# A change to a kernel

A Trainium2 kernel in Tile. Each change is traced through the code before it is run; then its result is given, and at the end why.

## The inputs

From the reference program:

~~~python
kernel_name = 'mk_perceiver_d1_seqx_r4_3a2d67'
~~~

The reference program's inputs, by name, type and shape:

~~~text
x: float32 [64, 64, 256]
ctx_1024: float32 [64, 256, 256]
L0_xattn_Wq: float32 [256, 256]
L0_xattn_bq: float32 [256]
L0_xattn_Wk: float32 [256, 256]
L0_xattn_bk: float32 [256]
L0_xattn_Wv: float32 [256, 256]
L0_xattn_bv: float32 [256]
L0_xattn_Wo: float32 [256, 256]
L0_xattn_bo: float32 [256]
L0_attn_w_qkv: float32 [256, 768]
L0_attn_b_qkv: float32 [768]
L0_attn_w_out: float32 [256, 256]
L0_attn_b_out: float32 [256]
L0_ffn_w_gate: float32 [1024, 256]
L0_ffn_w_up: float32 [1024, 256]
L0_ffn_w_down: float32 [256, 1024]
~~~

## The kernel

This version passes the check below. Lines that stand in the diff are not repeated here, as marked.

~~~python
from contextlib import ExitStack
import concourse.bass as bass
import concourse.tile as tile
from concourse import mybir
from concourse._compat import with_exitstack
F32 = mybir.dt.float32
BF16 = mybir.dt.bfloat16
AF = mybir.ActivationFunctionType
ALU = mybir.AluOpType
AX = mybir.AxisListType
PSUM = bass.MemoryType.PSUM
P = 128
D = 256
H = 16
E = D // H
KC = D // P
NJ = P // (2 * E)
B = 64
T = 64
S = 256
SC = S // P
G = 8
NG = B // G
NT = G * T
NI = NT // P
# ... lines 26 to 32 stand in the diff
def tile_perceiver(ctx: ExitStack, tc: tile.TileContext, a: dict, out: bass.AP):
    nc = tc.nc
    order = ctx.enter_context(ExitStack())
    const = ctx.enter_context(tc.tile_pool(name="const", bufs=1))
    io = ctx.enter_context(tc.tile_pool(name="io", bufs=3))
    act = ctx.enter_context(tc.tile_pool(name="act", bufs=2))
    att = ctx.enter_context(tc.tile_pool(name="att", bufs=2))
    small = ctx.enter_context(tc.tile_pool(name="small", bufs=4))
    ps_sc = ctx.enter_context(tc.tile_pool(name="ps_sc", bufs=1, space=PSUM))
    ps_mm = ctx.enter_context(tc.tile_pool(name="ps_mm", bufs=4, space=PSUM))
    def mm_tile(name, dtype=F32):
        return ps_mm.tile([P, 512 if dtype == F32 else 1024], dtype, tag="mm", name=name)
    def constant(name, dtype=F32, eng=None):
        src = a[name]
        t = const.tile(list(src.shape), dtype, name=name)
        (eng or nc.scalar).dma_start(t, src)
        return t
    def load_x(g):
        t = io.tile([P, NI, D], F32, tag="x", name=f"x_{g}", bufs=4)
        nc.sync.dma_start(t, a["x"][g])
        return t
    def load_ctx(bp):
        t = io.tile([P, KC, 2 * S], F32, tag="cT", name=f"cT_{bp}", bufs=2)
        nc.sync.dma_start(t, a["ctx"][bp])
        return t
    cTs = {0: load_ctx(0)}
    wT = {n: constant("w" + n, eng=nc.sync) for n in "kv"}
    bkc = constant("bk_c")
    xs = {0: load_x(0)}
    ident = constant("ident")
    wT["q"] = constant("wq", eng=nc.sync)
# ... lines 64 to 71 stand in the diff
    bvc, bv2c = constant("bv_c"), constant("bv2_c")
    brow = att.tile([P, 2, D], F32, tag="PT", name="brow")
    for i, name in enumerate(("bo_r", "bo2_r")):
        nc.scalar.dma_start(brow[:, i, :], a[name])
    xs[1] = load_x(1)
    wqkv = constant("wqkv", eng=nc.sync)
    wout = constant("wout", eng=nc.sync)
    ident16 = const.tile([P, P], BF16, name="ident16")
# ... lines 80 to 87 stand in the diff
    nc.gpsimd.memset(ones, 1.0)
    def query_bias(col, name):
        t = const.tile([P, KC, 2], F32, name=name)
        for hg in range(KC):
            nc.vector.tensor_scalar(t[:, hg, :], qpar, col[:, hg:hg + 1], None, ALU.mult)
        return t
    bqm, bqm2 = query_bias(bqc, "bqm"), query_bias(bqkc, "bqm2")
    def out_bias(w, vcol, brow, name):
        rep = att.tile([P, KC, P], F32, tag="PS", name=f"rep_{name}")
        nc.vector.tensor_copy(rep, vcol.unsqueeze(2).to_broadcast([P, KC, P]))
        pm = mm_tile(f"ob_{name}")
        for kc in range(KC):
            nc.tensor.matmul(pm[:, 0:D], rep[:, kc, :], w[:, kc, :], start=(kc == 0),
                             stop=(kc == KC - 1))
# ... lines 102 to 114 stand in the diff
        flat = raw.rearrange("p c d -> p (c d)")
        part = small.tile([P, 1], F32, tag="wpart", name=f"wpart_{name}")
        nc.vector.tensor_reduce(part, flat, AX.X, ALU.add, apply_absolute_value=True)
        total = mm_tile(f"wtotal_{name}")
        nc.tensor.matmul(total[:, 0:1], ones, part, start=True, stop=True)
        unit = const.tile([P, 1], F32, name=f"unit_{name}")
        nc.vector.tensor_scalar(unit, total[:, 0:1], 1.0 / (P * ni * no), EPS, ALU.mult, ALU.max)
        scale = small.tile([P, 1], F32, tag="wscale", name=f"wscale_{name}")
        nc.vector.reciprocal(scale, unit)
        nc.vector.tensor_scalar(flat, flat, scale, MAGIC, ALU.mult, ALU.add)
        nc.vector.tensor_scalar(flat, flat, MAGIC + 1.0, MAGIC - 1.0, ALU.min, ALU.max)
        t = const.tile([P, ni, no], BF16, name=f"wq_{name}")
        nc.gpsimd.tensor_scalar(t.rearrange("p c d -> p (c d)"), flat, MAGIC, None, ALU.subtract)
        return t, unit
    def ln_stats(src, name, mv, tiles):
        for i in tiles:
            st = small.tile([P, 6], F32, tag="st", name=f"st_{name}_{i}")
            nc.vector.bn_stats(st, src[:, i, :])
            nc.vector.bn_aggr(mv[:, i, :], st)
    def ln_rstd(mv, name):
        var = small.tile([P, NI], F32, tag="var", name=f"var_{name}")
        nc.gpsimd.tensor_scalar(var, mv[:, :, 1], EPS, None, ALU.add)
        y = small.tile([P, NI], F32, tag="rstd", name=f"rstd_{name}")
        nc.gpsimd.tensor_tensor(y, var, mhalf, ALU.pow)
        t = small.tile([P, NI], F32, tag="newton", name=f"newton_{name}")
        nc.gpsimd.tensor_tensor(t, y, y, ALU.mult)
# ... lines 141 to 155 stand in the diff
    def transposed(src, name, t, kc):
        pt = mm_tile(f"tp_{name}_{kc}")
        for i in range(NI):
            nc.tensor.transpose(pt[:, i * P:(i + 1) * P], src[:, i, kc * P:(kc + 1) * P], ident)
        nc.scalar.copy(t[:, kc, :], pt)
    def features(w, c0, src, name):
        pm = mm_tile(name)
        for kc in range(KC):
            nc.tensor.matmul(pm, w[:, kc, c0:c0 + P], src[:, kc, :], start=(kc == 0),
                             stop=(kc == KC - 1))
        return pm
    def queries(w, bias, xnT, name, qm, hg):
        pm = features(w, hg * P, xnT, f"q_{name}_{hg}")
        for h in range(2):
            nc.scalar.activation(qm[:, hg, :, h, :], pm.rearrange("p (b q) -> p b q", q=T),
                                 AF.Identity, bias=bias[:, hg, h:h + 1], scale=qpar[:, h:h + 1])
    def keys(w, c0, bias, src, name, kT, hg):
        pm = features(w, c0 + hg * P, src, f"k_{name}_{hg}")
        nc.scalar.activation(kT[:, hg, :], pm, AF.Identity, bias=bias)
    def values(w, c0, src, name, v, i0):
        pm = mm_tile(f"v_{name}_{i0}")
        for i in range(2):
            for kc in range(KC):
                nc.tensor.matmul(pm[:, i * D:(i + 1) * D],
                                 src[:, kc, (i0 + i) * P:(i0 + i + 1) * P],
                                 w[:, kc, c0:c0 + D], start=(kc == 0), stop=(kc == KC - 1))
        nc.scalar.copy(v[:, i0:i0 + 2, :], pm.rearrange("p (i d) -> p i d", d=D))
    def add_projected(w, yT, xg, name, i):
        pm = mm_tile(f"o_{name}_{i}")
        for kc in range(KC):
            nc.tensor.matmul(pm[:, 0:D], yT[:, kc, i * P:(i + 1) * P], w[:, kc, :], start=(kc == 0),
                             stop=(kc == KC - 1))
        later.append((0.5, lambda: nc.vector.tensor_tensor(xg[:, i, :], pm[:, 0:D], xg[:, i, :],
                                                           ALU.add)))
# ... lines 190 to 244 stand in the diff
        for hg in range(KC):
            for c in range(SC):
# ... lines 247 to 253 stand in the diff
                nc.tensor.matmul(av[2 * E * j:2 * E * (j + 1), D + hg * P:D + (hg + 1) * P],
                                 ones[:, 0:2 * E], pS[:, j, hg, :], start=True, stop=True)
        a4 = av.rearrange("p (c h q) -> p c h q", h=2, q=T)
        t = small.tile([P, 2 * KC, T], F32, tag="keep", name=f"keep_{n}", bufs=2)
        nc.scalar.activation(t, a4[:, :, 0, :], AF.Copy, scale=par[:, 0:1])
        later.append((1.4, lambda: cross_out(n, a4, t, yT)))
    def cross_out(n, a4, t, yT):
# ... lines 261 to 267 stand in the diff
        nm = f"s{g}"
        d, s, pTs = {}, {}, {}
        def add_cross(i):
            if not i:
                d["mv"] = moments(nm)
            add_projected(wT["o"], yTa, xg, f"a{g}", i)
            later_stats(xg, nm, d["mv"], (i,))
# ... lines 275 to 281 stand in the diff
            transposed(d["xn"], nm, d["xnT"], kc)
        def query(hg):
            if not hg:
                d["qm"] = act.tile([P, KC, G, 2, T], F32, tag="sqm", name=f"sqm_{g}", bufs=1)
            queries(wqkv, bqm2, d["xnT"], nm, d["qm"], hg)
        def key(hg):
            if not hg:
                d["kT"] = act.tile([P, KC, NT], F32, tag="skT", name=f"skT_{g}", bufs=1)
            keys(wqkv, D, bqkc[:, KC + hg:KC + hg + 1], d["xnT"], nm, d["kT"], hg)
        def value(i0):
            if not i0:
                d["v"] = act.tile([P, NI, D], F32, tag="sv", name=f"sv_{g}", bufs=1)
            values(wqkv, 2 * D, d["xnT"], nm, d["v"], i0)
        def scores(hg, j0):
            scs = [mm_tile(f"ssc_{g}_{hg}_{j0 + i}") for i in range(2)]
            for b in range(G):
                for h in range(2):
                    for i in range(2):
                        r = slice(2 * E * (j0 + i), 2 * E * (j0 + i + 1))
                        nc.tensor.matmul(scs[i][h * T:(h + 1) * T, b * T:(b + 1) * T],
                                         d["qm"][r, hg, b, h, :], d["kT"][r, hg, b * T:(b + 1) * T],
                                         start=True, stop=True)
            for i in range(2):
                later.append((1.4, lambda i=i: masked(hg, j0 + i, scs[i])))
        def masked(hg, j, sc):
            k = f"{nm}_{hg}_{j}"
            t = s[hg, j] = att.tile([P, G, T], F32, tag="s", name=f"s_{k}", bufs=4)
            nc.vector.tensor_tensor(t, sc.rearrange("p (b k) -> p b k", k=T),
                                    causal.unsqueeze(1).to_broadcast([P, G, T]), ALU.add)
            mx = small.tile([P, G], F32, tag="smax", name=f"smax_{k}")
            nc.vector.tensor_reduce(mx, t, AX.X, ALU.max)
            nc.gpsimd.tensor_tensor(t, t, mx.unsqueeze(2).to_broadcast([P, G, T]), ALU.subtract)
        def exps(hg, j0):
            for j in (j0, j0 + 1):
                nc.scalar.activation(s[hg, j], s[hg, j], AF.Exp)
        def normalise(hg, j0):
            for j in (j0, j0 + 1):
                later.append((0.85, lambda j=j: divided(hg, j)))
        def divided(hg, j):
            t = s[hg, j]
            tot = small.tile([P, G], F32, tag="stot", name=f"stot_{nm}_{hg}_{j}")
            nc.vector.reduce_sum(tot, t, axis=AX.X)
            nc.vector.reciprocal(tot, tot)
            nc.gpsimd.tensor_tensor(t, t, tot.unsqueeze(2).to_broadcast([P, G, T]), ALU.mult)
        def transpose(hg, j0):
            for j in (j0, j0 + 1):
                t = s.pop((hg, j))
                pt = mm_tile(f"stp_{g}_{hg}_{j}")
                for bp in range(G // 2):
                    nc.tensor.transpose(pt[:, bp * P:(bp + 1) * P],
                                        t[:, 2 * bp:2 * bp + 2, :].rearrange("p b k -> p (b k)"),
                                        ident)
                pT = pTs[hg, j] = att.tile([P, G // 2, P], F32, tag="spT", name=f"spT_{g}_{hg}_{j}",
                                           bufs=4)
                nc.scalar.copy(pT.rearrange("p b n -> p (b n)"), pt)
        def product(hg):
            if not hg:
                d["yT"] = act.tile([P, KC, NT], F32, tag="yT", name=f"yT_{nm}", bufs=3)
            av = [mm_tile(f"sav_{g}_{hg}_{bl}") for bl in range(2)]
            for bp in range(G // 2):
                for bl in range(2):
                    r = slice(bl * T, (bl + 1) * T)
                    for j in range(NJ):
                        d0 = hg * P + 2 * E * j
                        nc.tensor.matmul(av[bl][2 * E * j:2 * E * (j + 1), bp * P:(bp + 1) * P],
                                         d["v"][r, bp, d0:d0 + 2 * E], pTs[hg, j][r, bp, :], start=True,
                                         stop=True)
            for bl in range(2):
                a4 = av[bl].rearrange("p (bp h q) -> p bp h q", h=2, q=T)
                t = small.tile([P, G // 2, T], F32, tag="skeep", name=f"skeep_{g}_{hg}_{bl}", bufs=2)
                nc.scalar.activation(t, a4[:, :, 0, :], AF.Copy, scale=par[:, 0:1])
                later.append((0.5, lambda bl=bl, a4=a4, t=t: keep(hg, bl, a4, t)))
        def keep(hg, bl, a4, t):
            y4 = d["yT"][:, hg, :].rearrange("p (bp bl q) -> p bp bl q", bl=2, q=T)
            nc.vector.scalar_tensor_tensor(y4[:, :, bl, :], a4[:, :, 1, :], par[:, 1:2], t, ALU.mult,
                                           ALU.add)
        def add_self(i):
            if not i:
# ... lines 360 to 380 stand in the diff
        nc.vector.tensor_reduce(amax, src, AX.X, ALU.max, apply_absolute_value=True)
        nc.vector.tensor_scalar(amax, amax, EPS, None, ALU.max)
        scale = small.tile([P, k], F32, tag=f"qscale{k}", name=f"qscale_{name}")
        nc.vector.reciprocal(scale, amax)
        nc.vector.tensor_scalar(scale, scale, 127.0, None, ALU.mult)
        unit = small.tile([P, k], F32, tag=f"qunit{k}", name=f"qunit_{name}")
        nc.vector.tensor_scalar(unit, amax, 1.0 / 127.0, None, ALU.mult)
        return scale, unit
    def ffn(g, xg):
# ... lines 390 to 411 stand in the diff
                for kc in range(KC):
                    o = (i * KC + kc) * P
                    nc.tensor.transpose(pt[:, o:o + P], d["q"][:, i, kc * P:(kc + 1) * P], ident16)
            qT = d["qT"] = act.tile([P, NI, KC, P], BF16, tag="qT", name=f"qT_{nm}", bufs=1)
            nc.scalar.copy(qT.rearrange("p i k n -> p (i k n)"), pt)
        def gate_up(i, n0):
            gate, up = mm_tile(f"gate_{nm}_{i}_{n0}"), mm_tile(f"up_{nm}_{i}_{n0}")
            for w, pm in ((wg, gate), (wu, up)):
                for kc in range(KC):
                    nc.tensor.matmul(pm, d["qT"][:, i, kc, :], w[:, kc, n0:n0 + 512],
# ... lines 422 to 442 stand in the diff
                nc.tensor.transpose(pt[:, k * P:(k + 1) * P], hqs[i][:, k * P:(k + 1) * P], ident16)
            t = hqs[i] = act.tile([P, FC, P], BF16, tag="hqT", name=f"hqT_{nm}_{i}")
            nc.scalar.copy(t.rearrange("p k n -> p (k n)"), pt)
        def down(i):
            pm = mm_tile(f"down_{nm}_{i}")
            for k in range(FC):
                nc.tensor.matmul(pm[:, 0:D], hqs[i][:, k, :], wd[:, k, :], start=(k == 0),
                                 stop=(k == FC - 1))
            later.append((0.5, lambda: nc.vector.scalar_tensor_tensor(
                xg[:, i, :], pm[:, 0:D], units[i], xg[:, i, :], ALU.mult, ALU.add)))
        def first_half(i):
            if i >= 2 and i - 2 < NI:
                round_hidden(i - 2)
            if i < NI:
                gate_up(i, 0)
            if i >= 3:
                down(i - 3)
        def second_half(i):
            if i < NI:
                gate_up(i, 512)
            if 0 < i <= NI:
                later.append((2.1, lambda: scale_hidden(i - 1)))
            if i >= 2:
# ... lines 466 to 478 stand in the diff
    ready = [0, 0]
    place = [0]
    later = []
    owner = [None]
    def flush(us=1e9):
        while later and us > 0:
            t, f = later.pop(0)
            us -= t
            f()
    def run(k):
        if any(o == k for o in owner[1:]):
            flush()
            del owner[1:]
        _, _, f = streams[k].pop(0)
        had = len(later)
        f()
        if len(later) > had:
# ... lines 496 to 512 stand in the diff
            run(k)
            flush()
    def begin(k, steps):
        if not streams[k]:
            ready[k] = place[0]
        streams[k] += steps
        count[k] = len(steps)
    mvs = {}
    qms, kTs, vs, yTs = {}, {}, {}, {}
    def prepare(g):
        nm = f"a{g}"
        mv = moments(nm)
        for i0 in range(0, NI, 2):
            later_stats(xs[g], nm, mv, (i0, i0 + 1))
# ... lines 527 to 533 stand in the diff
            transposed(xn, nm, xnT, kc)
        qms[g] = act.tile([P, KC, G, 2, T], F32, tag="qm", name=f"qm_{g}")
        yTs[g] = act.tile([P, KC, NT], F32, tag="yT", name=f"yT_a{g}", bufs=3)
        yield
        for hg in range(KC):
            queries(wT["q"], bqm, xnT, nm, qms[g], hg)
            if g:
                add_bias(xs[g], bo_r, 2 * hg)
            yield
    def project(bp, half):
        if half == 0:
            kTs[bp] = att.tile([P, KC, 2 * S], F32, tag="kT", name=f"kT_{bp}")
        if half < 2:
            keys(wT["k"], 0, bkc[:, half:half + 1], cTs[bp], f"a{bp}", kTs[bp], half)
        if half == 2:
            vs[bp] = att.tile([P, 2 * SC, D], F32, tag="v", name=f"v_{bp}")
        if half >= 2:
            values(wT["v"], 0, cTs[bp], f"a{bp}", vs[bp], 2 * (half - 2))
        if half == 3 and bp + 2 < B // 2:
            cTs[bp + 2] = load_ctx(bp + 2)
    order.enter_context(tc.manual_schedule(engines={
        mybir.EngineType.PE, mybir.EngineType.Activation, mybir.EngineType.DVE,
        mybir.EngineType.Pool}))
    first = prepare(0)
    for _ in range(3):
        next(first)
        flush()
    for half in range(4):
# ... lines 562 to 598 stand in the diff
                    run(1)
            if g:
                xs[g + 1] = load_x(g + 1)
            ahead = prepare(g + 1)
        if n == 0:
            bo2_r = out_bias(wout, bv2c, brow[:, 1, :], "bo_r2")
        elif n == 1:
            for i0 in range(0, NI, 2):
                add_bias(xs[0], bo_r, i0)
        elif n == 2:
            wg, g_unit = load_quantised("gate", KC, FF, nc.sync)
        elif n == 4:
# ... lines 611 to 627 stand in the diff
    def tiles(w):
        return w.reshape(w.shape[0] // P, P, w.shape[1]).transpose(1, 0, 2)
    def column(v):
        return v.reshape(-1, P).T
    def row(v):
        return np.broadcast_to(v, (P, v.shape[0]))
# ... lines 634 to 641 stand in the diff
        "ctx": f("ctx_1024").reshape(B // 2, 2 * S, KC, P).transpose(0, 3, 2, 1),
# ... lines 643 to 650 stand in the diff
        "bqk_c": column(bqkv[:2 * D]), "bv2_c": column(bqkv[2 * D:]),
        "bo2_r": row(f("L0_attn_b_out")),
        "wqkv": tiles(f("L0_attn_w_qkv")), "wout": tiles(f("L0_attn_w_out")),
        "wgate": tiles(f("L0_ffn_w_gate").T), "wup": tiles(f("L0_ffn_w_up").T),
        "wdown": tiles(f("L0_ffn_w_down").T),
    }
    for n in "qkvo":
        r["w" + n] = tiles(f("L0_xattn_W" + n).T)
    return {k: np.ascontiguousarray(v) for k, v in r.items()}
def kernel(**inputs):
    import concourse.bacc as _bacc
    import concourse.tile as _tile
    from concourse import mybir as _mybir
    from concourse.bass_utils import run_bass_kernel_spmd as _run
    nc = _bacc.Bacc("TRN2", target_bir_lowering=False, num_devices=1)
    arrays, args = {}, {}
    for name, arr in _layouts(inputs).items():
        arrays[f"in_{name}_dram"] = arr
        args[name] = nc.dram_tensor(f"in_{name}_dram", arr.shape, _mybir.dt.from_np(arr.dtype),
                                    kind="ExternalInput").ap()
    out = nc.dram_tensor("out_0_dram", (NG, P, NI, D), F32, kind="ExternalOutput").ap()
    with _tile.TileContext(nc) as tc:
        tile_perceiver(tc, args, out)
    r = _run(nc, [arrays], core_ids=[0])
    got = r.results[0]["out_0_dram"].reshape(NG, P, NI, D)
    return got.transpose(0, 2, 1, 3).reshape(B, T, D)
~~~

## The check

Each version is built for the chip and then run in the instruction-level simulator with its race detector on. The run must end, and the outputs must be finite and agree with the reference within bounds. A version can fail by a data race, a semaphore race, a deadlock, NaN or inf, wrong values, a read of memory that it has not written, or a refusal by the build. The simulator fills memory that was never written with NaN and refuses most reads of bytes that still belong to an earlier tile. Tile gives a tile its slot at its first write; tiles of one tag take their slots in the order in which the code first writes them, while other ready work may be reordered; a deadlock over slots is found when the kernel is built. The race detector takes semaphore waits and drains, with what follows from them, as order. Queue order serves between TensorE's matmuls and transposes, except in the row-tile case below; on another engine it does not order a compute instruction's write after an earlier compute instruction's read, whatever the distance. It also counts as data races, when nothing orders them, two engines on one PSUM bank and 32-partition quadrant, reads included; two matmuls from different row tiles of one tiling mode into one bank and quadrant; and two Pool instructions in which different Q7 cores both read or both write the same 16 partitions, the cores being counted from each operand's start partition. A wait on an engine's compute instruction covers its earlier compute instructions. Most reads of SBUF or PSUM bytes last written under another tensor's name are refused, padding included.

## Change 1, to the kernel above

~~~diff
--- before.py
+++ after.py
@@ -26,7 +26,6 @@
 FF = 1024
 FC = FF // P
 MAGIC = 12582912.0
-NQ = 2 * T // 32
 NEG = -3.0e38
 EPS = 1e-5
 @with_exitstack
@@ -64,8 +63,8 @@
     par = constant("par")
     qpar = constant("qpar")
     bqc, bqkc = constant("bq_c"), constant("bqk_c")
-    mask = constant("mask")
-    term = constant("term")
+    bqc, bqkc = constant("bq_c"), constant("bqk_c")
+    sel = constant("sel", BF16)
     cTs[1] = load_ctx(1)
     wT["o"] = constant("wo", eng=nc.sync)
     causal = constant("causal")
@@ -80,8 +79,6 @@
     nc.vector.tensor_copy(ident16, ident)
     magic = const.tile([P, 1], F32, name="magic")
     nc.gpsimd.memset(magic, MAGIC)
-    unmagic = const.tile([P, 1], F32, name="unmagic")
-    nc.gpsimd.memset(unmagic, -MAGIC)
     mhalf = const.tile([P, NI], F32, name="mhalf")
     nc.gpsimd.memset(mhalf, -0.5)
     ones = const.tile([P, P], F32, name="ones")
@@ -102,13 +99,11 @@
         t = const.tile([P, D], F32, name=name)
         nc.vector.tensor_tensor(t, pm[:, 0:D], brow, ALU.add)
         return t
-    ones16 = const.tile([P, P], BF16, name="ones16")
-    nc.gpsimd.memset(ones16, 1.0)
-    m3s = []
+    msl = []
     for i in range(2):
-        t = const.tile([P, NJ, 4, KC * NQ], F32, name=f"m3_{i}")
+        t = const.tile([P, NJ, 32], BF16, name=f"msl_{i}")
         nc.gpsimd.memset(t, 0.0)
-        m3s.append(t)
+        msl.append(t)
     def load_quantised(name, ni, no, eng):
         raw = att.tile([P, ni, no], F32, tag="PT", name=f"wffn_{name}")
         eng.dma_start(raw, a["w" + name])
@@ -141,15 +136,12 @@
         nc.gpsimd.tensor_tensor(t, t, var, ALU.mult)
         nc.gpsimd.tensor_scalar(t, t, -0.5, 1.5, ALU.mult, ALU.add)
         nc.gpsimd.tensor_tensor(y, y, t, ALU.mult)
-        b = small.tile([P, NI], F32, tag="shift", name=f"shift_{name}")
-        nc.gpsimd.tensor_tensor(b, y, mv[:, :, 0], ALU.mult)
-        nc.gpsimd.tensor_scalar(b, b, -1.0, None, ALU.mult)
-        return y, b
-    def ln_apply(src, y, b, name):
-        xn = act.tile([P, NI, D], F32, tag="xn", name=f"xn_{name}")
+        return y
+    def ln_apply(src, mv, y, name):
+        xn = act.tile([P, NI, D], F32, tag="xn", name=f"xn_{name}", bufs=2)
         for i in range(NI):
-            nc.scalar.activation(xn[:, i, :], src[:, i, :], AF.Identity, bias=b[:, i:i + 1],
-                                 scale=y[:, i:i + 1])
+            nc.vector.tensor_scalar(xn[:, i, :], src[:, i, :], mv[:, i, 0:1], y[:, i:i + 1],
+                                    ALU.subtract, ALU.mult)
         return xn
     def moments(name):
         return small.tile([P, NI, 2], F32, tag="mv", name=f"mv_{name}")
@@ -190,55 +182,53 @@
     def add_bias(xg, bias, i0):
         nc.gpsimd.tensor_tensor(xg[:, i0:i0 + 2, :], xg[:, i0:i0 + 2, :],
                                 bias.unsqueeze(1).to_broadcast([P, 2, D]), ALU.add)
-    def scores(n, qm, kT):
-        sc = ps_sc.tile([P, NJ, SC, KC, P], F32, tag="sc", name=f"sc_{n}")
+    def scores_max(n, qm, kT):
+        sc = ps_sc.tile([P, NJ, 512], F32, tag="sc", name=f"sc_{n}")
         b, k0 = n % G, (n % 2) * S
         for hg in range(KC):
+            for j in range(NJ):
+                r = slice(2 * E * j, 2 * E * (j + 1))
+                nc.tensor.matmul(sc[:, j, hg * S:(hg + 1) * S],
+                                 qm[r, hg, b, :, :].rearrange("p h q -> p (h q)"),
+                                 kT[r, hg, k0:k0 + S], start=True, stop=True)
+        nm = small.tile([P, NJ, KC], F32, tag="nm", name=f"nm_{n}")
+        nc.vector.tensor_reduce(nm, sc.rearrange("p j (c s) -> p j c s", s=S), AX.X, ALU.max,
+                                negate=True)
+        ms = msl[n % 2]
+        nc.vector.tensor_copy(ms[:, :, 0:KC], nm)
+        nc.vector.tensor_tensor(nm, nm, ms[:, :, 0:KC], ALU.subtract)
+        nc.vector.tensor_copy(ms[:, :, KC:2 * KC], nm)
+        nc.vector.tensor_tensor(ms[:, :, 2 * KC:3 * KC], nm, ms[:, :, KC:2 * KC], ALU.subtract)
+        return ms
+    def max_rows(n, ms):
+        pt = mm_tile(f"mtp_{n}", BF16)
+        nc.tensor.transpose(pt[:, 0:P], ms.rearrange("p j s -> p (j s)"), ident16)
+        mT = small.tile([P, P], BF16, tag="mT", name=f"mT_{n}", bufs=2)
+        nc.scalar.copy(mT, pt[:, 0:P])
+        return mT
+    def probabilities(n, qm, kT, mT):
+        b, k0 = n % G, (n % 2) * S
+        sc = ps_sc.tile([P, NJ, 512], F32, tag="sc", name=f"scT_{n}")
+        for hg in range(KC):
+            for j in range(NJ):
+                r = slice(2 * E * j, 2 * E * (j + 1))
+                nc.tensor.matmul(sc[:, j, hg * S:(hg + 1) * S], sel[r, hg, :],
+                                 mT[r, :].unsqueeze(1).to_broadcast([2 * E, SC, P]),
+                                 start=True, stop=False, skip_group_check=True)
             for c in range(SC):
                 for j in range(NJ):
                     r = slice(2 * E * j, 2 * E * (j + 1))
-                    nc.tensor.matmul(sc[:, j, c, hg, :], kT[r, hg, k0 + c * P:k0 + (c + 1) * P],
+                    o = hg * S + c * P
+                    nc.tensor.matmul(sc[:, j, o:o + P], kT[r, hg, k0 + c * P:k0 + (c + 1) * P],
                                      qm[r, hg, b, :, :].rearrange("p h q -> p (h q)"),
-                                     start=not (hg or c), stop=False, skip_group_check=True)
-        tm = small.tile([P, NJ, SC, KC * NQ], F32, tag="tm", name=f"tm_{n}", bufs=2)
-        nc.vector.tensor_reduce(tm.rearrange("p j c m -> p (j c m)"),
-                                sc.rearrange("p j c g (b i) -> p (j c g b) i", i=32), AX.X, ALU.max,
-                                apply_transpose=True)
-        m3 = m3s[n % 2]
-        nc.vector.tensor_tensor(m3[:, :, 0:3, :],
-                                tm[:, :, 0:1, :].to_broadcast([P, NJ, 3, KC * NQ]),
-                                tm[:, :, 1:2, :].to_broadcast([P, NJ, 3, KC * NQ]), ALU.max)
-        return sc, m3
-    def max_rows(n, m3):
-        pt = mm_tile(f"mtp_{n}")
-        nc.tensor.transpose(pt[:, 0:P], m3.rearrange("p j t m -> p (j t m)"), ident)
-        x = small.tile([P, 32], F32, tag="mx", name=f"mx_{n}", bufs=2)
-        for k in range(2):
-            t = small.tile([P, 32], BF16, tag="mt", name=f"mt_{n}_{k}")
-            if not k:
-                for o in (x, t):
-                    nc.vector.tensor_reduce(o, pt[:, 0:P].rearrange("p (r i) -> p i r", i=32), AX.X,
-                                            ALU.max, negate=True)
-            else:
-                nc.vector.tensor_copy(t, x)
-            nc.vector.scalar_tensor_tensor(x, t, term[:, k:k + 1], x, ALU.mult, ALU.add)
-        mr = small.tile([P, KC * NQ, 32], BF16, tag="mr", name=f"mr_{n}", bufs=2)
-        nc.vector.tensor_tensor(mr, x.unsqueeze(1).to_broadcast([P, KC * NQ, 32]),
-                                mask.unsqueeze(2).to_broadcast([P, KC * NQ, 32]), ALU.mult)
-        return mr
-    def probabilities(n, sc, mr):
-        for j in range(NJ):
-            r = slice(2 * E * j, 2 * E * (j + 1))
-            nc.tensor.matmul(sc[:, j].rearrange("p c g q -> p (c g q)"), ones16[r, :],
-                             mr[r].rearrange("p m i -> p (m i)").unsqueeze(1)
-                             .to_broadcast([2 * E, SC, KC * P]),
-                             start=False, stop=True, skip_group_check=True)
-        pT = att.tile([P, NJ, SC, KC, P], F32, tag="PT", name=f"PT_{n}")
+                                     start=False, stop=True, skip_group_check=True)
+        pT = att.tile([P, NJ, KC, SC, P], F32, tag="PT", name=f"PT_{n}")
         pS = att.tile([P, NJ, KC, P], F32, tag="PS", name=f"PS_{n}")
         for j in range(0, NJ, 2):
-            nc.scalar.activation(pT[:, j:j + 2].rearrange("p j c g q -> p j (c g q)"),
-                                 sc[:, j:j + 2].rearrange("p j c g q -> p j (c g q)"), AF.Exp)
-            nc.gpsimd.tensor_tensor(pS[:, j:j + 2], pT[:, j:j + 2, 0], pT[:, j:j + 2, 1], ALU.add)
+            nc.scalar.activation(pT[:, j:j + 2].rearrange("p j c k n -> p j (c k n)"), sc[:, j:j + 2, :],
+                                 AF.Exp)
+            nc.gpsimd.tensor_tensor(pS[:, j:j + 2], pT[:, j:j + 2, :, 0, :], pT[:, j:j + 2, :, 1, :],
+                                    ALU.add)
         return pT, pS
     def cross_av(n, pT, pS, v, yT):
         av = mm_tile(f"av_{n}")
@@ -247,7 +237,7 @@
                 for j in range(NJ):
                     d0 = hg * P + 2 * E * j
                     nc.tensor.matmul(av[2 * E * j:2 * E * (j + 1), hg * P:(hg + 1) * P],
-                                     v[:, (n % 2) * SC + c, d0:d0 + 2 * E], pT[:, j, c, hg, :],
+                                     v[:, (n % 2) * SC + c, d0:d0 + 2 * E], pT[:, j, hg, c, :],
                                      start=(c == 0), stop=(c == SC - 1))
         for hg in range(KC):
             for j in range(NJ):
@@ -261,7 +251,7 @@
         nc.vector.scalar_tensor_tensor(t, a4[:, :, 1, :], par[:, 1:2], t, ALU.mult, ALU.add)
         nc.vector.reciprocal(t[:, KC:, :], t[:, KC:, :])
         b = n % G
-        nc.gpsimd.tensor_tensor(yT[:, :, b * T:(b + 1) * T], t[:, 0:KC, :], t[:, KC:, :], ALU.mult)
+        nc.vector.tensor_tensor(yT[:, :, b * T:(b + 1) * T], t[:, 0:KC, :], t[:, KC:, :], ALU.mult)
     def later_stats(src, name, mv, tiles):
         later.append((0.6 * len(tiles), lambda: ln_stats(src, name, mv, tiles)))
     def self_attention(g, xg, yTa):
@@ -275,7 +265,7 @@
         def root():
             d["y"] = ln_rstd(d["mv"], nm)
         def norm():
-            d["xn"] = ln_apply(xg, *d["y"], nm)
+            d["xn"] = ln_apply(xg, d["mv"], d["y"], nm)
         def turn(kc):
             if not kc:
                 d["xnT"] = act.tile([P, KC, NT], F32, tag="xnT", name=f"xnT_{nm}")
@@ -360,21 +350,21 @@
                 mvs[g] = moments(f"f{g}")
             add_projected(wout, d["yT"], xg, nm, i)
             later_stats(xg, f"f{g}", mvs[g], (i,))
-        def step(kind, lag, *calls):
-            return kind, lag, lambda: [f(*k) for f, *k in calls]
+        def step(pe, lag, *calls):
+            return pe, lag, lambda: [f(*k) for f, *k in calls]
         return [
-            *(step("H", 1, (add_cross, i)) for i in range(NI)), step("Z", 1, (root,)),
-            step("Z", 2, (norm,)), step("L", 1, (turn, 0)), step("L", 1, (turn, 1)),
-            step("L", 1, (query, 0)),
-            step("L", 1, (key, 0)), step("L", 1, (query, 1)), step("L", 1, (key, 1)),
-            step("H", 1, (scores, 0, 0)), step("L", 1, (value, 0)), step("H", 1, (scores, 0, 2)),
-            step("L", 1, (value, 2), (exps, 0, 0)), step("Z", 1, (normalise, 0, 0), (exps, 0, 2)),
-            step("L", 2, (transpose, 0, 0), (normalise, 0, 2)), step("H", 1, (scores, 1, 0)),
-            step("L", 1, (transpose, 0, 2)), step("H", 1, (scores, 1, 2)),
-            step("H", 1, (product, 0), (exps, 1, 0)), step("Z", 1, (normalise, 1, 0), (exps, 1, 2)),
-            step("L", 2, (transpose, 1, 0), (normalise, 1, 2)), step("Z", 1, (add_bias, xg, bo2_r, 0)),
-            step("L", 1, (transpose, 1, 2)), step("H", 1, (product, 1), (add_bias, xg, bo2_r, 2)),
-            *(step("H", 1, (add_self, i)) for i in range(NI))]
+            *(step(True, 1, (add_cross, i)) for i in range(NI)), step(False, 1, (root,)),
+            step(False, 2, (norm,)), step(True, 1, (turn, 0)), step(True, 1, (turn, 1)),
+            step(True, 1, (query, 0)),
+            step(True, 1, (key, 0)), step(True, 1, (query, 1)), step(True, 1, (key, 1)),
+            step(True, 1, (scores, 0, 0)), step(True, 1, (value, 0)), step(True, 1, (scores, 0, 2)),
+            step(True, 1, (value, 2), (exps, 0, 0)), step(False, 1, (normalise, 0, 0), (exps, 0, 2)),
+            step(True, 2, (transpose, 0, 0), (normalise, 0, 2)), step(True, 1, (scores, 1, 0)),
+            step(True, 1, (transpose, 0, 2)), step(True, 1, (scores, 1, 2)),
+            step(True, 1, (product, 0), (exps, 1, 0)), step(False, 1, (normalise, 1, 0), (exps, 1, 2)),
+            step(True, 2, (transpose, 1, 0), (normalise, 1, 2)), step(False, 1, (add_bias, xg, bo2_r, 0)),
+            step(True, 1, (transpose, 1, 2)), step(True, 1, (product, 1), (add_bias, xg, bo2_r, 2)),
+            *(step(True, 1, (add_self, i)) for i in range(NI))]
     def row_scale(src, name):
         k = src.shape[1]
         amax = small.tile([P, k], F32, tag=f"amax{k}", name=f"amax_{name}")
@@ -390,22 +380,23 @@
         nm = f"f{g}"
         d, h, hqs, units, scs = {}, {}, {}, {}, {}
         def root():
-            d["y"] = ln_rstd(mvs.pop(g), nm)
+            d["mv"] = mvs.pop(g)
+            d["y"] = ln_rstd(d["mv"], nm)
         def norm():
-            d["xn"] = ln_apply(xg, *d["y"], nm)
+            d["xn"] = ln_apply(xg, d["mv"], d["y"], nm)
         def row_scales():
             later.append((2.3, scale_rows))
         def scale_rows():
             scale, unit = row_scale(d["xn"], f"x{g}")
             u = d["u"] = small.tile([P, 2, NI], F32, tag="units", name=f"units_{g}", bufs=2)
-            nc.vector.tensor_scalar(u[:, 0, :], unit, g_unit, 0.5, ALU.mult, ALU.mult)
+            nc.vector.tensor_scalar(u[:, 0, :], unit, g_unit, None, ALU.mult)
             nc.vector.tensor_scalar(u[:, 1, :], unit, u_unit, None, ALU.mult)
             for i in range(NI):
                 nc.vector.tensor_scalar(d["xn"][:, i, :], d["xn"][:, i, :], scale[:, i:i + 1], MAGIC,
                                         ALU.mult, ALU.add)
         def round_rows():
             d["q"] = act.tile([P, NI, D], BF16, tag="q", name=f"q_{nm}", bufs=1)
-            nc.scalar.activation(d["q"], d["xn"], AF.Identity, bias=unmagic)
+            nc.vector.tensor_scalar(d["q"], d["xn"], MAGIC, 127.0, ALU.subtract, ALU.min)
         def turn_rows():
             pt = mm_tile(f"qtp_{nm}", BF16)
             for i in range(NI):
@@ -422,21 +413,19 @@
                                      start=(kc == 0), stop=(kc == KC - 1))
             if not n0:
                 h[i] = act.tile([P, 1, FF], F32, tag="h", name=f"h_{nm}_{i}")
-            a = h[i][:, 0, n0:n0 + 512]
-            t, u = (act.tile([P, 512], F32, tag=k, name=f"{k}_{nm}_{i}_{n0}") for k in ("tanh", "up"))
-            nc.scalar.activation(t, gate, AF.Tanh, scale=d["u"][:, 0, i:i + 1])
-            nc.scalar.activation(a, gate, AF.Copy, scale=d["u"][:, 0, i:i + 1])
-            nc.scalar.activation(u, up, AF.Copy, scale=d["u"][:, 1, i:i + 1])
-            nc.gpsimd.tensor_tensor(a, a, u, ALU.mult)
-            nc.gpsimd.tensor_tensor(t, t, a, ALU.mult)
-            nc.gpsimd.tensor_tensor(a, a, t, ALU.add)
+            sl = act.tile([P, 512], F32, tag="silu", name=f"silu_{nm}_{i}_{n0}")
+            nc.scalar.activation(sl, gate, AF.Silu, scale=d["u"][:, 0, i:i + 1])
+            later.append((0.75, lambda: nc.vector.scalar_tensor_tensor(
+                h[i][:, 0, n0:n0 + 512], up, d["u"][:, 1, i:i + 1], sl, ALU.mult, ALU.mult)))
         def scale_hidden(i):
             scs[i], units[i] = row_scale(h[i], f"h{nm}_{i}")
             nc.vector.tensor_tensor(units[i], units[i], d_unit, ALU.mult)
         def round_hidden(i):
             nc.scalar.activation(h[i], h[i], AF.Identity, scale=scs[i], bias=magic)
+            later.append((0.8, lambda: subtract(i)))
+        def subtract(i):
             hq = hqs[i] = act.tile([P, FF], BF16, tag="hq", name=f"hq_{nm}_{i}", bufs=1)
-            nc.scalar.activation(hq, h[i][:, 0, :], AF.Identity, bias=unmagic)
+            nc.vector.tensor_scalar(hq, h[i][:, 0, :], MAGIC, 127.0, ALU.subtract, ALU.min)
         def turn_hidden(i):
             pt = mm_tile(f"hqtp_{nm}_{i}", BF16)
             for k in range(FC):
@@ -466,13 +455,13 @@
                 turn_hidden(i - 2)
         def store():
             nc.gpsimd.dma_start(out[g], xg)
-        steps = [("Z", 1, root), ("Z", 2, norm), ("Z", 1, row_scales), ("Z", 2, round_rows),
-                 ("L", 1, turn_rows)]
+        steps = [(False, 1, root), (False, 2, norm), (False, 1, row_scales), (False, 2, round_rows),
+                 (True, 1, turn_rows)]
         for i in range(NI + 3):
-            steps.append(("H" if i >= 3 else "L", 1, lambda i=i: first_half(i)))
+            steps.append((True, 1, lambda i=i: first_half(i)))
             if i < NI + 2:
-                steps.append(("L", 1, lambda i=i: second_half(i)))
-        return steps + [("Z", 1, store)]
+                steps.append((True, 1, lambda i=i: second_half(i)))
+        return steps + [(False, 1, store)]
     LEFT = 4
     streams = [[], []]
     count = [1, 1]
@@ -496,17 +485,16 @@
             owner.append(k)
         if streams[k]:
             ready[k] = place[0] + streams[k][0][1]
-    def fill(kind):
+    def fill():
         place[0] += 1
         able = [k for k in range(2) if len(streams[k]) > LEFT * k and ready[k] <= place[0]]
         for k in list(able):
-            if streams[k][0][0] == "Z":
+            if not streams[k][0][0]:
                 run(k)
-                if not streams[k] or ready[k] > place[0] or streams[k][0][0] == "Z":
+                if not streams[k] or ready[k] > place[0] or not streams[k][0][0]:
                     able.remove(k)
         if able:
-            run(max(able, key=lambda k: (streams[k][0][0] == kind,
-                                         len(streams[k]) / count[k] - 0.4 * k)))
+            run(max(able, key=lambda k: len(streams[k]) / count[k] - 0.4 * k))
     def finish(k):
         flush()
         while streams[k]:
@@ -527,7 +515,7 @@
         yield
         y = ln_rstd(mv, nm)
         yield
-        xn = ln_apply(xs[g], *y, nm)
+        xn = ln_apply(xs[g], mv, y, nm)
         yield
         xnT = act.tile([P, KC, NT], F32, tag="xnT", name=f"xnT_{nm}")
         for kc in range(KC):
@@ -562,37 +550,35 @@
         project(0, half)
     for _ in first:
         pass
-    sc, m3 = scores(0, qms[0], kTs[0])
+    ms = scores_max(0, qms[0], kTs[0])
     bo_r = out_bias(wT["o"], bvc, brow[:, 0, :], "bo_r1")
     ahead = iter(())
-    done = None
     for n in range(B):
         g, b, bp = n // G, n % G, n // 2
-        if done is not None:
-            cross_av(n - 1, *done, vs[(n - 1) // 2], yTs[(n - 1) // G])
-        if bp + 1 < B // 2:
-            project(bp + 1, 2 * (n % 2))
-        flush(1.5)
-        fill("L")
-        mr = max_rows(n, m3)
+        mT = max_rows(n, ms)
         flush()
         if b == 0 and g:
             finish(0)
             begin(0, self_attention(g - 1, xs[g - 1], yTs[g - 1]))
             if g > 1:
                 begin(1, ffn(g - 2, xs[g - 2]))
-        for _ in range(2):
-            fill("H")
-            flush()
-        done = probabilities(n, sc, mr)
+        fill()
+        flush()
+        pT, pS = probabilities(n, qms[g], kTs[bp], mT)
+        fill()
+        flush()
+        if bp + 1 < B // 2:
+            project(bp + 1, 2 * (n % 2))
+        fill()
+        flush()
+        if n + 1 < B:
+            ms = scores_max(n + 1, qms[(n + 1) // G], kTs[(n + 1) // 2])
+        cross_av(n, pT, pS, vs[bp], yTs[g])
+        next(ahead, None)
+        fill()
         if bp + 1 < B // 2:
             project(bp + 1, 2 * (n % 2) + 1)
-        next(ahead, None)
-        fill("H")
-        flush()
-        fill("L")
-        if n + 1 < B:
-            sc, m3 = scores(n + 1, qms[(n + 1) // G], kTs[(n + 1) // 2])
+        fill()
         if b == 1 and g + 1 < NG:
             if g > 2:
                 while len(streams[1]) > count[1]:
@@ -611,17 +597,17 @@
             wu, u_unit = load_quantised("up", KC, FF, nc.sync)
         elif n == 6:
             wd, d_unit = load_quantised("down", FC, D, nc.sync)
-    cross_av(B - 1, *done, vs[B // 2 - 1], yTs[NG - 1])
     finish(0)
     begin(0, self_attention(NG - 1, xs[NG - 1], yTs[NG - 1]))
     begin(1, ffn(NG - 2, xs[NG - 2]))
     while streams[0]:
-        fill("L")
+        fill()
         flush()
     begin(1, ffn(NG - 1, xs[NG - 1]))
     finish(1)
     order.close()
 def _layouts(inputs):
+    import ml_dtypes
     import numpy as np
     def f(name):
         return np.asarray(inputs[name], dtype=np.float32)
@@ -634,8 +620,8 @@
     bqkv = f("L0_attn_b_qkv")
     first = (np.arange(P) // E) % 2 == 0
     par = np.stack([first, ~first], 1).astype(np.float32)
-    own, t = np.arange(P) % (KC * NQ), np.arange(P) % 32 // (KC * NQ)
-    mask = (own[:, None] == np.arange(KC * NQ)) & (t[:, None] < 3)
+    slot = np.arange(P) % 32
+    sel = np.stack([(slot < 3 * KC) & (slot % KC == hg) for hg in range(KC)], 1)
     q = np.arange(P) % T
     r = {
         "x": f("x").reshape(NG, NI, P, D).transpose(0, 2, 1, 3),
@@ -643,8 +629,7 @@
         "ident": np.eye(P, dtype=np.float32),
         "par": par,
         "qpar": par * E ** -0.5,
-        "mask": mask.astype(np.float32),
-        "term": -np.stack([t >= 1, t >= 2], 1).astype(np.float32),
+        "sel": np.broadcast_to(sel[:, :, None], (P, KC, P)).astype(ml_dtypes.bfloat16),
         "causal": np.where(np.arange(T)[None, :] <= q[:, None], 0.0, NEG).astype(np.float32),
         "bq_c": column(f("L0_xattn_bq")), "bk_c": column(f("L0_xattn_bk")),
         "bv_c": column(f("L0_xattn_bv")), "bo_r": row(f("L0_xattn_bo")),
~~~

### Trace

1. Hunks, in order.
   - NQ goes. `bqc, bqkc` are loaded twice; `sel` (BF16) replaces `mask` and `term`. `unmagic` and `ones16` go. `m3s` becomes `msl`, two BF16 [P, 4, 32] tiles.
   - `ln_rstd` returns only `y`. `ln_apply` moves to VectorE, reading `mv` and `y`.
   - `scores`/`probabilities` become `scores_max`, `max_rows`, `probabilities`. Tag "sc" now holds two tiles per n; tags "nm" and "mT" are new; PT becomes [j, hg, c, P].
   - `cross_av` is reindexed; the last product of `cross_out` moves to VectorE.
   - Step kinds become booleans. The ffn uses Silu, a deferred product into `h`, and a deferred `subtract`.
   - `fill` loses its kind. The main loop is reordered: `cross_av(n)` in the same trip, and `next(ahead, None)` after `scores_max(n + 1)`.
   - `_layouts` produces `sel`.

2. Does the doubled constant break? `const.tile(..., name=name)` with bufs=1 gives the second `bq_c` the first one's slot. The first tile has one accessor, its DMA, so the second DMA waits for that alone. Both bring the same bytes, and all readers use the second tile. There is no cycle. How the builder treats a repeated name is not printed.

3. Is `sel` legal and right? `sel[:, :, None]` broadcasts to (128, 2, 128) in bfloat16, made contiguous; the tile is BF16, so the scalar-queue DMA casts nothing. `slot < 6 and slot % 2 == hg` picks slots hg, 2+hg, 4+hg. `ms` writes 0:2, 2:4, 4:6, each with hg as the low index. Slots 6 to 31 hold the memset zeros. Row 32j+s of `mT` is slot s of j, and it is sliced by `r`. The selection agrees.

4. PSUM flags in `probabilities`. For hg=0, `sel` writes bank j, columns 0:256, start=True; then c=0 adds at 0:128 and c=1 at 128:256. For hg=1, start=True on columns 256:512 clears the bank's bits. The Trainium skill's PSUM page says that a first matmul clears bits and not data over the bank, which spoils only a group still open. hg=0 has no later matmul, so its data stays. Row tile j writes only bank j, so different row tiles never meet in a bank here.

5. Space and slots for "sc": [P, 4, 512] F32 is four banks, and ps_mm holds four more, eight in total. sc_n is released by `tensor_reduce`, scT_n by the two Exp activations. `scores_max(n+1)` follows those readers in the code, so no later PE instruction is needed to free the slot.

6. Operands. The transpose writes BF16 from BF16 `ms` with `ident16`, 128 elements at unit step. `nc.scalar.copy` reads it from PSUM. `nm - ms` mixes F32 and BF16 in SBUF on one start partition. In `ln_apply` both pointer scalars are F32 and so have the same dtype, which is what the VectorE page demands of two pointer scalars in one instruction. PT is written as (hg, c, n), matching column `hg*S + c*P`, and read as `pT[:, j, hg, c, :]`. These agree.

7. ffn. `h` has two slots. In `first_half(i)` the deferred list receives `subtract(i-2)`, then the product writing h_i. The third `h` therefore waits on an earlier instruction of the same list. `run` flushes before the same stream's next step, so `hqs[i-2]` exists when `turn_hidden` asks for it. Silu with scale gate unit times row unit equals the old half-tanh form. The "silu" tag has at most two tiles pending.

8. mm slots. After `cross_av(n)`, av waits in `later`; a `scores` step may add two tiles and a `first_half` more. The DVE instructions releasing them depend on PE work already issued and come in FIFO order. A PE wait for a slot therefore ends; no cycle appears.

9. Keys across the pair boundary. At even n `project(bp+1, 0)` and `project(bp+1, 1)` write both key halves; at odd n come value halves 2 and 3. `scores_max(n+1)` at odd n finds kT complete. At n=0, for `scores_max(1)`, kT_0 is from the setup. Value half 3 lands after `cross_av(n)` but before `cross_av(n+1)`.

10. Queries across the group boundary: is qm_1 complete when `scores_max(8, qms[1], kTs[4])` runs in trip n=7? The generator `prepare(g + 1)` advances thus: call 1 statistics, call 2 `ln_rstd`, call 3 `ln_apply`, call 4 both `transposed` and the allocation of `qms[g]`, call 5 `queries(..., 0)`, call 6 `queries(..., 1)`. The yields after the statistics and the others stand at function level, one each.

11. Count the calls. `ahead = prepare(g + 1)` is assigned under `b == 1`, at the end of trip n=1, after that trip's `next(ahead, None)`, which met `iter(())`. Trips n=2, 3, 4, 5, 6 make calls 1 to 5. In trip n=7 the order is now
    `ms = scores_max(n + 1, ...)`, `cross_av(...)`, `next(ahead, None)`.
    Call 6 comes after the scores. In the old loop `next(ahead, None)` preceded `scores(n + 1, ...)`, so its sixth call in trip 7 was just in time.

12. Can another line supply call 6? No `fill`, `finish` or `run` touches `ahead`; the streams carry only self attention and ffn. The one other consumer, `for _ in first`, drains prepare(0) alone. So in trip 7, `scores_max` with hg=0 reads written queries, while hg=1 issues `qm[r, 1, 0, :, :]` of qm_1 as lhsT, for which no write has yet been traced. A dependency tracker can order a read only after writes traced earlier; the write of call 6 becomes a later write over the read.

13. What bytes are these? Tag "qm" sits in `act` with two buffers; qm_0 holds one and is still read by earlier trips, while qm_1 takes the other at its first write, call 5. Its hg=1 half was never written. The simulator has NaN there. For n=15 the half would belong to an older qm tile. The first encounter is at n=7, on the first hg=1 matmul, on any schedule, since PE order is manual.

14. Remaining places. `cross_out(n)` is flushed after `max_rows(n+1)` and before `begin(0, self_attention(...))`, and the tail's `finish(0)` flushes first. `mv` lives one step longer, about three live of four slots. Neither fails.

15. Weighing. The late sixth call is certain and independent of timing. The doubled constant is only a small doubt earlier in the build. The forecast is a read of the unwritten second half of qm_1 by `scores_max(8)`; NaN spreading into the maxima would be the consequence of that same read, hence the second choice of label.

Verdict before the run: it reads memory that it has not written, or goes out of bounds (chance of passing: 4 in 100).

### Result

The version read memory that it had not written, or went out of bounds.

~~~text
RuntimeError: Attempt to read data for sbuf tensor qm_1_859 (id: 115) accessed memory that's uninitialized
~~~

## Trying a fix

Steps 10 to 13 already found this fault. The `qm_1` in the message is the query tile of group 1: `prepare(1)` fills its second half only on call 6, which trip 7 makes after `scores_max(8, ...)`. The suffix 859 and id 115 are labels of the message. The sixth call must precede those scores.

~~~diff
--- before.py
+++ after.py
@@ -572,8 +572,8 @@
         fill()
         flush()
+        next(ahead, None)
         if n + 1 < B:
             ms = scores_max(n + 1, qms[(n + 1) // G], kTs[(n + 1) // 2])
         cross_av(n, pT, pS, vs[bp], yTs[g])
-        next(ahead, None)
         fill()
         if bp + 1 < B // 2:
~~~

Call 6 now writes both variants of the second query half before trip 7 reads them, and the same holds at each later group boundary. Calls still fall one to a trip, with a flush between the queued statistics and `ln_rstd`. No tile is added. The remaining risk is a fault beyond trip 7 that the early stop hid, such as a race in the reordered streams; it looks smaller than the case for passing. Chance of passing: 80 in 100.

The patched version passed the check.

The run confirms that call 6 has to precede `scores_max(8, ...)`, and no later fault showed; the patched version was not run on a chip. The patch cures the fault. It gives up one piece of the reordering: the work of `next(ahead, None)` again stands before the next scores in the engines' manual order, as in the passing kernel. Moving `scores_max` below `next(ahead, None)` is another place to mend, untested.

## Why change 1 failed

The rule that decides the case, that bytes must be written before they are read, comes from the check. Before the change `next(ahead, None)` stood before `scores(n + 1, ...)`, which protected the second query half. A chip would read leftover bytes too (not run). The subtracted maximum cancels in the softmax, so modest leftovers might do no damage, but NaN or huge ones would spoil the output.

The trace in hindsight. The forecast before the first run was right, and steps 10 to 13 decided it. Step 12 says "The one other consumer, `for _ in first`"; there are two, since `for _ in range(3):` with `next(first)` also advances `prepare(0)`. This leaves the count for `ahead` unchanged. Step 14's "about three live of four slots" is an estimate never counted on the page. Its "`cross_out(n)` is flushed after `max_rows(n+1)`" names only the latest point: the fills after `cross_av(n)` call `run`, which flushes the whole list when `owner` holds that stream, so it can be issued earlier. Step 10 says that the yields "stand at function level", but the one behind calls 5 and 6 stands inside `for hg in range(KC)`; the count of six is right. The patched version keeps the doubled `bqc, bqkc` line, which settles the doubt of steps 2 and 15, and its pass bears out, for the build and the simulator, the conclusions of steps 5 to 8 on slots and operands.

To carry over. When a reordered loop moves a consumer ahead of the call that advances a generator, count the yields against the calls made before the first use of each tile it writes, including its last part.
